# First trips of the projection and counting loops peeled, zero-count waits dropped, and the node-tile input buffer and its semaphore made single

A Trainium2 kernel in raw Bass, reviewed for correctness before it was run.

## The reference

~~~python
import numpy as np
import jax
import jax.numpy as jnp
def _softmax(x, axis=-1):
    return jax.nn.softmax(x, axis=axis)
def _gelu(x):
    return jax.nn.gelu(x, approximate=True)
def _silu(x):
    return jax.nn.silu(x)
def _sigmoid(x):
    return jax.nn.sigmoid(x)
def _layernorm(x, axis=-1, eps=1e-05):
    m = jnp.mean(x, axis=axis, keepdims=True)
    v = jnp.var(x, axis=axis, keepdims=True)
    return (x - m) / jnp.sqrt(v + eps)
def _scatter_add(tgt, idx, src, axis=0):
    return tgt.at[idx].add(src)
def _segment_sum(src, seg, n):
    return jax.ops.segment_sum(src, seg, n)
kernel_name = 'mk_gnn_resnorm_d2_gnn_r8_08a7a4'
def setup_inputs(seed: int=0):
    np.random.seed(seed)
    _w = jnp.asarray
    def _rec_inputs():
        import jax
        import jax.numpy as jnp
        _gk = jax.random.key(seed)
        x = -0.000202 + 1 * jax.random.normal(jax.random.fold_in(_gk, 1), (6250, 128), jnp.float32)
        _s = jax.random.randint(jax.random.fold_in(_gk, 2), (100000,), 0, 6250, jnp.int32)
        _d = jax.random.randint(jax.random.fold_in(_gk, 3), (100000,), 0, 6250, jnp.int32)
        _loop = jnp.arange(6250, dtype=jnp.int32)
        src = jnp.concatenate([_s, _d, _loop])
        dst = jnp.concatenate([_d, _s, _loop])
        _o = jnp.argsort(dst, stable=True)
        src = src[_o]
        dst = dst[_o]
        edge_type_3 = jax.random.randint(jax.random.fold_in(_gk, 13), (206250,), 0, 3, jnp.int32)
        edge_weight1 = jax.random.uniform(jax.random.fold_in(_gk, 14), (206250, 1), jnp.float32, 0.0, 1)
        return (x, src, dst, edge_type_3, edge_weight1)
    x, src, dst, edge_type_3, edge_weight1 = _rec_inputs()
    def _L0_gnn_setup():
        import jax, jax.numpy as jnp
        import numpy as np
        N_NODES = 6250
        N_EDGES = 37500
        INPUT_DIM = 128
        HIDDEN_DIM = 256
        NUM_HEADS = 8
        HEAD_DIM = HIDDEN_DIM // NUM_HEADS
        NUM_EDGE_TYPES = 3
        key = jax.random.key(seed)
        ks = jax.random.split(key, 12)
        s_in = 1.0 / np.sqrt(INPUT_DIM)
        s_hid = 1.0 / np.sqrt(HIDDEN_DIM)
        return {'node_features': jax.random.normal(ks[0], (N_NODES, INPUT_DIM), jnp.float32), 'edges': jax.random.randint(ks[1], (N_EDGES, 2), 0, N_NODES), 'edge_types': jax.random.randint(ks[2], (N_EDGES,), 0, NUM_EDGE_TYPES), 'Wq': jax.random.normal(ks[3], (HIDDEN_DIM, INPUT_DIM), jnp.float32) * s_in, 'bq': jax.random.normal(ks[4], (HIDDEN_DIM,), jnp.float32) * s_in, 'Wk': jax.random.normal(ks[5], (HIDDEN_DIM, INPUT_DIM), jnp.float32) * s_in, 'bk': jax.random.normal(ks[6], (HIDDEN_DIM,), jnp.float32) * s_in, 'Wv': jax.random.normal(ks[7], (HIDDEN_DIM, INPUT_DIM), jnp.float32) * s_in, 'bv': jax.random.normal(ks[8], (HIDDEN_DIM,), jnp.float32) * s_in, 'edge_emb': jax.random.normal(ks[9], (NUM_EDGE_TYPES, HIDDEN_DIM), jnp.float32), 'Wo': jax.random.normal(ks[10], (INPUT_DIM, HIDDEN_DIM), jnp.float32) * s_hid, 'bo': jax.random.normal(ks[11], (INPUT_DIM,), jnp.float32) * s_hid}
    _L0_gnn_all = _L0_gnn_setup()
    _L0_gnn_in = {k: v for k, v in _L0_gnn_all.items() if k in ('Wq', 'bq', 'Wk', 'bk', 'Wv', 'bv', 'edge_emb', 'Wo', 'bo')}
    del _L0_gnn_all
    def _L1_gnn_setup():
        import jax, jax.numpy as jnp
        import numpy as np
        N_NODES = 12500
        N_EDGES = 200000
        DIM = 128
        def _gcn_layer(x, row, col, ew, W, b):
            n = x.shape[0]
            h = x @ W.T + b
            ones = jnp.ones_like(ew)
            deg = jax.ops.segment_sum(ones, col, num_segments=n)
            dinv = jnp.where(deg > 0, deg ** (-0.5), 0.0)
            norm = dinv[row] * ew * dinv[col]
            msgs = norm[:, None] * h[row]
            return jax.ops.segment_sum(msgs, col, num_segments=n)
        key = jax.random.key(seed)
        ks = jax.random.split(key, 8)
        x = jax.random.normal(ks[0], (N_NODES, DIM), dtype=jnp.float32)
        row = jax.random.randint(ks[1], (N_EDGES,), 0, N_NODES)
        off = jax.random.randint(ks[2], (N_EDGES,), 1, N_NODES)
        col = (row + off) % N_NODES
        edge_index = jnp.stack([row, col]).astype(jnp.int64)
        edge_weight = jax.random.uniform(ks[3], (N_EDGES, 1), dtype=jnp.float32)
        s = 1.0 / np.sqrt(DIM)
        W1 = jax.random.uniform(ks[4], (DIM, DIM), jnp.float32, -s, s)
        b1 = jax.random.uniform(ks[5], (DIM,), jnp.float32, -s, s)
        W2 = jax.random.uniform(ks[6], (DIM, DIM), jnp.float32, -s, s)
        b2 = jax.random.uniform(ks[7], (DIM,), jnp.float32, -s, s)
        return {'x': x, 'edge_index': edge_index, 'edge_weight': edge_weight, 'W1': W1, 'b1': b1, 'W2': W2, 'b2': b2}
    _L1_gnn_all = _L1_gnn_setup()
    _L1_gnn_in = {k: v for k, v in _L1_gnn_all.items() if k in ('W1', 'b1', 'W2', 'b2')}
    del _L1_gnn_all
    return {'x': x, 'src': src, 'dst': dst, 'edge_type_3': edge_type_3, 'edge_weight1': edge_weight1, 'L0_gnn_Wq': _L0_gnn_in['Wq'], 'L0_gnn_bq': _L0_gnn_in['bq'], 'L0_gnn_Wk': _L0_gnn_in['Wk'], 'L0_gnn_bk': _L0_gnn_in['bk'], 'L0_gnn_Wv': _L0_gnn_in['Wv'], 'L0_gnn_bv': _L0_gnn_in['bv'], 'L0_gnn_edge_emb': _L0_gnn_in['edge_emb'], 'L0_gnn_Wo': _L0_gnn_in['Wo'], 'L0_gnn_bo': _L0_gnn_in['bo'], 'L1_gnn_W1': _L1_gnn_in['W1'], 'L1_gnn_b1': _L1_gnn_in['b1'], 'L1_gnn_W2': _L1_gnn_in['W2'], 'L1_gnn_b2': _L1_gnn_in['b2']}
def reference(x, src, dst, edge_type_3, edge_weight1, L0_gnn_Wq, L0_gnn_bq, L0_gnn_Wk, L0_gnn_bk, L0_gnn_Wv, L0_gnn_bv, L0_gnn_edge_emb, L0_gnn_Wo, L0_gnn_bo, L1_gnn_W1, L1_gnn_b1, L1_gnn_W2, L1_gnn_b2):
    import jax
    import jax.numpy as jnp
    def _L0_gnn_ref(node_features, edges, edge_types, Wq, bq, Wk, bk, Wv, bv, edge_emb, Wo, bo):
        import jax, jax.numpy as jnp
        import numpy as np
        N_NODES = 6250
        N_EDGES = 37500
        INPUT_DIM = 128
        HIDDEN_DIM = 256
        NUM_HEADS = 8
        HEAD_DIM = HIDDEN_DIM // NUM_HEADS
        NUM_EDGE_TYPES = 3
        Q = (node_features @ Wq.T + bq).reshape(-1, NUM_HEADS, HEAD_DIM)
        K = (node_features @ Wk.T + bk).reshape(-1, NUM_HEADS, HEAD_DIM)
        V = (node_features @ Wv.T + bv).reshape(-1, NUM_HEADS, HEAD_DIM)
        src = edges[:, 0]
        tgt = edges[:, 1]
        scale = 1.0 / jnp.sqrt(jnp.float32(HEAD_DIM))
        scores = jnp.einsum('ehd,egd->ehg', Q[src], K[tgt]) * scale
        attn = jax.nn.softmax(scores, axis=-1)
        msg = jnp.einsum('ehg,egd->ehd', attn, V[tgt]).reshape(-1, HIDDEN_DIM)
        msg = msg + edge_emb[edge_types]
        out_e = msg @ Wo.T + bo
        messages = jax.ops.segment_sum(out_e, src, num_segments=N_NODES)
        return messages
    def _L1_gnn_ref(x, edge_index, edge_weight, W1, b1, W2, b2):
        import jax, jax.numpy as jnp
        import numpy as np
        N_NODES = 12500
        N_EDGES = 200000
        DIM = 128
        def _gcn_layer(x, row, col, ew, W, b):
            n = x.shape[0]
            h = x @ W.T + b
            ones = jnp.ones_like(ew)
            deg = jax.ops.segment_sum(ones, col, num_segments=n)
            dinv = jnp.where(deg > 0, deg ** (-0.5), 0.0)
            norm = dinv[row] * ew * dinv[col]
            msgs = norm[:, None] * h[row]
            return jax.ops.segment_sum(msgs, col, num_segments=n)
        n = x.shape[0]
        loop = jnp.arange(n, dtype=edge_index.dtype)
        row = jnp.concatenate([edge_index[0], loop])
        col = jnp.concatenate([edge_index[1], loop])
        ew = jnp.concatenate([edge_weight[:, 0], jnp.ones((n,), x.dtype)])
        h = _gcn_layer(x, row, col, ew, W1, b1)
        h = jax.nn.relu(h)
        h = _gcn_layer(h, row, col, ew, W2, b2)
        return jax.nn.sigmoid(h)
    edge_index = jnp.stack([src, dst])
    edge_index_t = jnp.stack([src, dst], axis=1)
    x = _layernorm(x + _L0_gnn_ref(x, edge_index_t, edge_type_3, L0_gnn_Wq, L0_gnn_bq, L0_gnn_Wk, L0_gnn_bk, L0_gnn_Wv, L0_gnn_bv, L0_gnn_edge_emb, L0_gnn_Wo, L0_gnn_bo), axis=-1)
    x = _layernorm(x + _L1_gnn_ref(x, edge_index, edge_weight1, L1_gnn_W1, L1_gnn_b1, L1_gnn_W2, L1_gnn_b2), axis=-1)
    return x
_drawn_inputs = setup_inputs
def setup_inputs(seed=0):
    import zlib
    import numpy as np
    out = dict(_drawn_inputs(seed))
    spreads = {}
    factors = {'edge_weight1': 26.29,
     'L0_gnn_bq': 5.534,
     'L0_gnn_bk': 5.178,
     'L1_gnn_W1': 4.939,
     'L1_gnn_b1': 8.0,
     'L1_gnn_W2': 3.591,
     'L1_gnn_b2': 8.0}
    for name, (base, spread) in spreads.items():
        noise = np.random.default_rng([zlib.crc32(name.encode()), seed]).standard_normal(out[name].shape)
        drawn = base * np.exp(spread * noise) if base else spread * noise
        out[name] = jnp.asarray(drawn.astype(out[name].dtype))
    for name, factor in factors.items():
        out[name] = (out[name] * factor).astype(out[name].dtype)
    return out
~~~

## The kernel before

This version passed the check below.

Parts that the change does not touch are left out, as marked.

~~~python
import concourse.bass as bass
from concourse import mybir
from contextlib import ExitStack
F32, I32, BF16 = mybir.dt.float32, mybir.dt.int32, mybir.dt.bfloat16
ALU = mybir.AluOpType
ACT = mybir.ActivationFunctionType
AX = mybir.AxisListType
P = 128
N = 6250
E = 206250
NB = 49
NP = NB * P
WIN = 8
NW = NP // WIN
HI, LO = 25, 32
GT = 16
T = -(-E // (P * GT)) * GT
NG = T // GT
TC = -(-T // P)
H, D, HD = 8, 32, 256
TYPES = 3
GS = 8
NTILE = -(-(E // P + NW + (T * P - E) // P + 1) // GS) * GS
NGS = NTILE // GS
MC = -(-NTILE // P)
AW = D + TYPES
GE = 8
BIG = 1.0e30
EPS = 1e-5
PAD_SRC, PAD_DST = N + 14, NP - 1
NCH = 7
NACC = 2 * NB + 1
class Steps:
    def __init__(self, eng, sem, base=0):
        self.eng, self.sem, self.base, self.n = eng, sem, base, 0
    def do(self, ins):
        self.n += 1
        ins.then_inc(self.sem, 1)
        return self.n
    def need(self, n):
        self.eng.wait_ge(self.sem, self.base + n)
    def link(self, ins):
        self.need(self.do(ins))
def gnn_kernel(nc, x, src, dst, etype, ew, Wq, bq, Wk, bk, Wv, bv, emb, Wo, bo, W1, b1, W2, b2, out, dbg=None, stop=99):
    ctx = ExitStack()
    with ctx:
        def sb(name, shape, dt=F32):
            return ctx.enter_context(nc.sbuf_tensor(name, shape, dt))
        def sem(name):
            return ctx.enter_context(nc.semaphore(name))
        def dram(name, shape, dt=F32):
            return nc.dram_tensor(name, shape, dt).ap()
        xpad2 = dram("xpad", (NP + P, P))
        xpad = xpad2[0:NP, :]
        kv_tab = dram("kv_tab", (NP, 2 * HD))
        qt_tab = dram("qt_tab", (NW, P, WIN * H))
        win_row = dram("win_row", (TC * P * P,))
        hi_row = dram("hi_row", (TC * P * P,))
        recs = dram("recs", (NTILE * P, 4), I32)
        start_row = dram("start_row", (HI * LO,))
        map_row = dram("map_row", (P * MC,), I32)
        msg_tab = dram("msg_tab", (NP, HD))
        cnt_tab = dram("cnt_tab", (NP, TYPES))
        x1_tab = dram("x1_tab", (NP, P))
        h_tab = [dram("h1_tab", (NP, P)), dram("h2_tab", (NP, P))]
        min_row = dram("min_row", (TC * P,))
        outpad = dram("outpad", (NP, P))
        ident = sb("ident", [P, P])
        identb = sb("identb", [P, P], BF16)
        iota_i = sb("iota_i", [P, P], I32)
# ... lines 71 to 89 left out
        srcI = sb("srcI", [P, TC * P], I32)
        dinv = sb("dinv", [P, NB])
        mapsb = sb("mapsb", [1, P * MC], I32)
        arena = sb("arena", [P, NW * AW])
# ... lines 94 to 102 left out
        psum = ctx.enter_context(nc.psum_tensor("psum", [P, 8 * 512], F32))
        PS = [psum[:, 512 * i:512 * (i + 1)] for i in range(8)]
        SB = [psum[:, 0:1024], psum[:, 1024:2048]]
        PSM = PS[7].bitcast(BF16)
        FULL = E // P
        REST = E - FULL * P
        LC = TC - 1
        LROWS = FULL - LC * P
# ... lines 111 to 123 left out
        with nc.Block() as block:
            @block.gpsimd
            def _(pool):
                st = Steps(pool, s_c)
                st.do(nc.gpsimd.memset(ident[:], 0.0))
                st.do(nc.gpsimd.memset(tri[:], 1.0))
                st.do(nc.gpsimd.memset(triT[:], 1.0))
# ... lines 131 to 133 left out
                st.link(nc.gpsimd.iota(pcol_i[:], pattern=[[0, 1]], base=0, channel_multiplier=1))
                st.do(nc.gpsimd.affine_select(out=ident[:], in_=ident[:], compare_op=ALU.not_equal, fill=1.0,
                                              base=0, pattern=[[-1, P]], channel_multiplier=1))
                st.do(nc.gpsimd.affine_select(out=tri[:], in_=tri[:], compare_op=ALU.is_gt, fill=0.0,
# ... lines 138 to 142 left out
                st.do(nc.gpsimd.tensor_scalar(npcol[:], pcol[:], -1.0, None, ALU.mult))
                st.do(nc.gpsimd.tensor_copy(identb[:], ident[:]))
            NCONST = 14
            @block.sync
# ... lines 147 to 235 left out
            def _(pe):
                pe.wait_ge(s_c, NCONST)
                n = 0
                for a in (0, 1, 2, 3, "local"):
# ... lines 240 to 242 left out
                    for c in range(0, TC, 4):
                        if n >= 4:
                            pe.wait_ge(s_tc, n - 3)
                        for k in range(min(4, TC - c)):
                            frm = raw[:, 0].bitcast(F32)[:, c + k, :] if a == "local" else rawf[:, a, c + k, :]
                            last = nc.tensor.transpose(PS[n % 4][:, k * P:(k + 1) * P], frm, ident[:])
                        last.then_inc(s_tp, 1)
                        n += 1
                pe.wait_ge(s_wl, 13 * 16)
                for g in range(3):
                    pe.wait_ge(s_tc, n - 3)
                    for k in range(4):
                        i = 4 * g + k
                        if i < 10:
                            last = nc.tensor.transpose(PS[n % 4][:, k * P:(k + 1) * P], wraw[:, i, :], ident[:])
                        else:
                            last = nc.tensor.transpose(PS[n % 4][:, k * P:k * P + TYPES], wraw[0:TYPES, i, :], ident[0:TYPES, 0:TYPES])
                    last.then_inc(s_tp, 1)
                    n += 1
                pe.wait_ge(s_tc, n)
                pe.wait_ge(s_embT, 2)
                nc.tensor.matmul(PS[4][0:TYPES, 0:P], embT[:, 0, :], woT[:, 0, :], start=True, stop=False)
                nc.tensor.matmul(PS[4][0:TYPES, 0:P], embT[:, 1, :], woT[:, 1, :], start=False, stop=True).then_inc(s_ebo, 1)
        if stop == 1:
            dump(nc, ctx, dbg, [winT[:, 0:1616], localT[:, 0:1616], dstT[:, 0:1616], wT[:, 0:1616], ebo[:], widest[:]])
            return
        kvb = sb("kvb", [P, 2 * HD])
        bq4 = sb("bq4", [H, 4, D])
        bqT = sb("bqT", [P, H])
        wq4 = carve(0, H * P).rearrange("p (h r d) -> p h r d", h=H, r=4)
        xt_in = [carve(1024 + P * i, P) for i in range(2)]
        xT = carve(1280, P)
        kv_out = carve(1408, 2 * HD)
        qt_out = carve(1920, P * H)
        ohlo = [carve(3072 + 256 * i, 256, BF16).rearrange("p (t d) -> p t d", t=GT) for i in range(2)]
        ohhi = [carve(3584 + 256 * i, 200, BF16).rearrange("p (t d) -> p t d", t=GT) for i in range(2)]
        prefill = carve(4096, 2400, I32)
        startb = carve(6500, NW)
        junk = carve(7300, NW)
        tau_i = carve(8100, MC, I32)
        tau = carve(8120, MC)
        mapf = carve(8140, MC)
        map_i = carve(8160, MC, I32)
        ntile_i = carve(8200, LO, I32)
        ntile = carve(8240, LO)
        incl = carve(8280, LO)
        ones_r = carve(8320, LO)
        start = carve(8360, LO)
        carry = sb("carry", [HI, LO])
        rowmax = carve(8400, P)
        passes = sb("passes", [1, 1], I32)
        s_k2 = sem("s_kvq_consts")
        s_b2 = sem("s_biases_loaded")
        s_bqp = sem("s_bq_transposed")
        s_bqc = sem("s_bq_copied")
        s_xin = [sem(f"s_x_in{i}") for i in range(2)]
        s_xp = sem("s_x_transposed")
        s_xc = sem("s_xT_copied")
        s_kvp = sem("s_kv_product")
        s_kvc = sem("s_kv_biased")
        s_qp = sem("s_q_product")
        s_qc = sem("s_q_biased")
        s_kvs = sem("s_kv_stored")
        s_qs = sem("s_q_stored")
        s_oh = sem("s_onehots")
        s_cn = sem("s_counted")
        s_hb = sem("s_hi_base")
        s_p2 = sem("s_prefix")
# ... lines 311 to 313 left out
        s_maps = sem("s_map_stored")
        s_rp = sem("s_prefill")
        s_rps = sem("s_prefilled")
        s_tau = sem("s_tau")
        s_wm = sem("s_widest_row")
        with nc.Block() as block:
            @block.sync
            def _(sp):
                sp.dma_start(kvb[:, 0:HD], bcast_rows(bk, P, HD)).then_inc(s_b2, 16)
                sp.dma_start(kvb[:, HD:], bcast_rows(bv, P, HD)).then_inc(s_b2, 16)
                for r in range(4):
                    sp.dma_start(bq4[:, r, :], bq.rearrange("(h d) -> h d", h=H)).then_inc(s_b2, 16)
                sp.dma_start(xt_in[0], xpad[0:P, :]).then_inc(s_xin[0], 16)
                sp.wait_ge(s_rp, 4)
                for k in range(4):
                    r = NTILE * P // 4
                    sp.dma_start(recs[k * r:(k + 1) * r, :].rearrange("(p r) w -> p (r w)", p=P), prefill).then_inc(s_rps, 16)
                xnext = xpad2[P:P + NP, :]
                with sp.Fori(0, NB) as i:
                    sp.wait_ge(s_xp, i + 1)
                    sp.dma_start(xt_in[0], xnext[bass.ds(i * P, P), :]).then_inc(s_xin[0], 16)
                    sp.wait_ge(s_kvc, i + 1)
                    sp.dma_start(kv_tab[bass.ds(i * P, P), :], kv_out).then_inc(s_kvs, 16)
                    sp.wait_ge(s_qc, i * H + H)
                    sp.dma_start(qt_tab[bass.ds(i * GT, GT), :, :].rearrange("w p c -> p w c"),
                                 qt_out.rearrange("p (w c) -> p w c", w=GT)).then_inc(s_qs, 16)
                sp.wait_ge(s_xin[0], 16 * (NB + 1))
                sp.wait_ge(s_kvs, 16 * NB)
                sp.wait_ge(s_qs, 16 * NB)
                sp.wait_ge(s_p2, 6)
                sp.dma_start(start_row.rearrange("(h l) -> h l", h=HI), start[0:HI, :]).then_inc(s_st, 16)
                sp.wait_ge(s_st, 16)
                sp.dma_start(startb, bcast_rows(start_row, P, NW)).then_inc(s_stb, 16)
                sp.wait_ge(s_map, MC + 2)
                sp.dma_start(map_row.rearrange("(p c) -> p c", p=P), map_i).then_inc(s_maps, 16)
                sp.wait_ge(s_maps, 16)
                sp.dma_start(mapsb[:], map_row.unsqueeze(0)).then_inc(s_maps, 16)
                sp.wait_ge(s_maps, 32)
                sp.wait_ge(s_rps, 64)
# ... lines 353 to 356 left out
                rp.do(nc.gpsimd.memset(v[:, :, 0:1], 0))
                rp.do(nc.gpsimd.memset(v.bitcast(F32)[:, :, 1:3], -1.0))
                rp.do(nc.gpsimd.memset(v[:, :, 3:4], 0))
                rp.do(nc.gpsimd.memset(ones_r, 1.0))
                nc.gpsimd.iota(tau_i, pattern=[[1, MC]], base=0, channel_multiplier=MC).then_inc(s_tau, 1)
                pool.wait_ge(s_tau, 1)
                nc.gpsimd.tensor_copy(tau, tau_i).then_inc(s_tau, 1)
            @block.scalar
            def _(act):
                act.wait_ge(s_bqp, 1)
                nc.scalar.activation(bqT[:], PS[5][:, 0:H], ACT.Copy).then_inc(s_bqc, 1)
                act.wait_ge(s_bqc, 1)
                with act.Fori(0, NB) as i:
                    act.wait_ge(s_xp, i + 1)
                    nc.scalar.activation(xT, PS[0][:, 0:P], ACT.Copy).then_inc(s_xc, 1)
                    act.wait_ge(s_qp, i + 1)
                    act.wait_ge(s_qs, i * 16)
                    to = qt_out.rearrange("p (n h) -> p n h", h=H)
                    for h in range(H):
                        nc.scalar.activation(to[:, :, h], PS[2 + h // 4][:, (h % 4) * P:(h % 4 + 1) * P], ACT.Identity,
                                             bias=bqT[:, h:h + 1]).then_inc(s_qc, 1)
            @block.vector
            def _(dve):
                nc.vector.tensor_copy(wq4, wqkvT[:, 0, :].rearrange("p (h d) -> p h d", h=H).unsqueeze(2)
                                      .to_broadcast([P, H, 4, D])).then_inc(s_k2, 1)
                dve.wait_ge(s_b2, 6 * 16)
                with dve.Fori(0, NB) as i:
                    dve.wait_ge(s_kvp, i + 1)
                    dve.wait_ge(s_kvs, i * 16)
                    nc.vector.tensor_tensor(kv_out, PS[1][:, :], kvb[:], ALU.add).then_inc(s_kvc, 1)
                def onehots(g, b, use):
                    at = bass.ds(g * GT, GT)
                    nc.vector.tensor_tensor(ohlo[b], loT[:, at].unsqueeze(2).to_broadcast([P, GT, LO]),
                                            iota[:, 0:LO].unsqueeze(1).to_broadcast([P, GT, LO]), ALU.is_equal).then_inc(s_oh, 1)
                    nc.vector.tensor_tensor(ohhi[b], hiT[:, at].unsqueeze(2).to_broadcast([P, GT, HI]),
                                            iota[:, 0:HI].unsqueeze(1).to_broadcast([P, GT, HI]), ALU.is_equal).then_inc(s_oh, 1)
                onehots(0, 0, 0)
                with dve.Fori(0, NG // 2) as i:
                    dve.wait_ge(s_cn, i * 2)
                    onehots(i * 2 + 1, 1, None)
                    dve.wait_ge(s_cn, i * 2 + 1)
                    onehots(i * 2 + 2, 0, None)
                st = Steps(dve, s_p2)
                dve.wait_ge(s_cn, NG + 1)
                dve.wait_ge(s_rp, 4)
                st.link(nc.vector.tensor_scalar(ntile_i[0:HI, :], PS[4][0:HI, 0:LO], float(P - 1), None, ALU.add))
                st.link(nc.vector.tensor_scalar(ntile_i[0:HI, :], ntile_i[0:HI, :], 7, None, ALU.arith_shift_right))
                st.link(nc.vector.tensor_copy(ntile[0:HI, :], ntile_i[0:HI, :]))
                st.link(nc.vector.tensor_tensor_scan(incl[0:HI, :], ones_r[0:HI, :], ntile[0:HI, :], 0.0, ALU.mult, ALU.add))
                st.link(nc.vector.tensor_tensor(start[0:HI, :], incl[0:HI, :], ntile[0:HI, :], ALU.subtract))
                dve.wait_ge(s_hb, 1)
                st.link(nc.vector.tensor_scalar(start[0:HI, :], start[0:HI, :], PS[5][0:HI, 64:65], None, ALU.add))
                st.link(nc.vector.tensor_scalar(carry[:], start[0:HI, :], float(P), None, ALU.mult))
                dve.wait_ge(s_wm, 1)
# ... lines 411 to 415 left out
                mp = Steps(dve, s_map)
                for c in range(MC):
                    mp.link(nc.vector.tensor_scalar(junk, startb, tau[:, c:c + 1], 0.0, ALU.is_le, ALU.add,
                                                    accum_out=mapf[:, c:c + 1]))
                mp.link(nc.vector.tensor_scalar(mapf, mapf, -1.0, None, ALU.add))
                mp.link(nc.vector.tensor_copy(map_i, mapf))
            @block.tensor
            def _(pe):
                pe.wait_ge(s_b2, 6 * 16)
                nc.tensor.transpose(PS[5][:, 0:H], bq4[:].rearrange("h r d -> h (r d)"), ident[0:H, 0:H]).then_inc(s_bqp, 1)
                nc.tensor.transpose(PS[6][0:1, 0:P], widest[:], ident[:]).then_inc(s_wm, 1)
                pe.wait_ge(s_k2, 1)
                with pe.Fori(0, NB) as i:
                    pe.wait_ge(s_xin[0], i * 16 + 16)
                    pe.wait_ge(s_xc, i)
                    nc.tensor.transpose(PS[0][:, 0:P], xt_in[0], ident[:]).then_inc(s_xp, 1)
                    pe.wait_ge(s_xc, i + 1)
                    pe.wait_ge(s_kvc, i)
                    nc.tensor.matmul(PS[1][:, :], xT, wqkvT[:, 1:3, :].rearrange("p a f -> p (a f)"), start=True, stop=True).then_inc(s_kvp, 1)
                    pe.wait_ge(s_qc, i * H)
                    for h in range(H):
                        last = nc.tensor.matmul(PS[2 + h // 4][:, (h % 4) * P:(h % 4 + 1) * P],
                                                wq4[:, h].rearrange("p r d -> p (r d)"), xT, start=True, stop=True)
                    last.then_inc(s_qp, 1)
                nc.tensor.matmul(PS[4][0:HI, 0:LO], zero_b[:, 0:HI], zero_b[:, 0:LO], start=True, stop=False)
                def count(g, b):
                    pe.wait_ge(s_oh, g * 2 + 2)
                    for t in range(GT):
                        last = nc.tensor.matmul(PS[4][0:HI, 0:LO], ohhi[b][:, t, :], ohlo[b][:, t, :], start=False, stop=False)
                    last.then_inc(s_cn, 1)
                with pe.Fori(0, NG // 2) as i:
                    count(i * 2, 0)
                    count(i * 2 + 1, 1)
                count(NG - 1, 0)
                nc.tensor.matmul(PS[4][0:HI, 0:LO], zero_b[:, 0:HI], zero_b[:, 0:LO], start=False, stop=True).then_inc(s_cn, 1)
                pe.wait_ge(s_p2, 4)
                nc.tensor.matmul(PS[5][0:HI, 64:65], triT[0:HI, 0:HI], incl[0:HI, LO - 1:LO], start=True, stop=True).then_inc(s_hb, 1)
# ... lines 453 to 467 left out
        LG = GT + 1
# ... lines 469 to 490 left out
        s_hc = sem("s_tile_counts")
        s_h1 = sem("s_hi_onehotT")
        s_v3 = sem("s_sort_steps")
        s_lk = sem("s_bases_looked_up")
# ... lines 495 to 499 left out
        KR, KS, KM, KA = GT, GT + 3, GT + 5, GT + 15
        with nc.Block() as block:
            @block.sync
            def _(sp):
                def group(g, u, b):
                    sp.wait_ge(s_v3, (g - 2) * KA + KR) if not isinstance(g, int) or g >= 2 else None
                    sp.dma_start(win_b[b], win_row[bass.ds(g * G2, G2)].unsqueeze(0).to_broadcast([P, G2])).then_inc(s_wb[b], 16)
                    sp.wait_ge(s_h1, (g - 2) * 2 + 1) if not isinstance(g, int) or g >= 2 else None
                    sp.dma_start(hi_b[b][0:HI], hi_row[bass.ds(g * G2, G2)].unsqueeze(0).to_broadcast([HI, G2])).then_inc(s_hb3[b], 16)
                group(0, 0, 0)
                group(1, 0, 1)
                with sp.Fori(1, NG // 2) as i:
                    group(i * 2, i, 0)
                    group(i * 2 + 1, i, 1)
                group(NG - 1, 0, 0)
            @block.gpsimd
            def _(pool):
                def group(g, b):
                    pool.wait_ge(s_v3, (g + 1) * KA)
                    pool.sem_inc(s_go, 1)
                    for t in range(GT):
                        nc.gpsimd.indirect_dma_start(recs, bass.IndirectOffsetOnAxis(ap=addr[b][:, t:t + 1], axis=0),
                                                     rec[b][:, t, :], None).then_inc(s_sc[b], 16)
                with pool.Fori(0, NG // 2) as i:
                    group(i * 2, 0)
                    group(i * 2 + 1, 1)
                group(NG - 1, 0)
                pool.wait_ge(s_sc[0], 16 * GT * (NG // 2 + 1))
                pool.wait_ge(s_sc[1], 16 * GT * (NG // 2))
            @block.scalar
            def _(act):
                def group(g, i, b):
                    act.wait_ge(s_hb3[b], i * 16 + 16)
                    act.wait_ge(s_h1, g * 2)
                    nc.scalar.activation(habs[0:HI], hi_b[b][0:HI], ACT.Abs, bias=npcol[0:HI, :]).then_inc(s_h1, 1)
                    act.wait_ge(s_h1, g * 2 + 1)
                    if not isinstance(g, int) or g >= 2:
                        act.wait_ge(s_lk, g - 1)
                    nc.scalar.activation(hiT1[b][0:HI], habs[0:HI], ACT.Relu, bias=1.0, scale=-1.0).then_inc(s_h1, 1)
                group(0, 0, 0)
                group(1, 0, 1)
                with act.Fori(1, NG // 2) as i:
                    group(i * 2, i, 0)
                    group(i * 2 + 1, i, 1)
                group(NG - 1, NG // 2, 0)
                act.wait_ge(s_dgc, NG + 1)
                nc.scalar.activation(dinv[:], PS[2][:, 0:NB], ACT.Sqrt, bias=1.0).then_inc(s_sq, 1)
            @block.vector
            def _(dve):
# ... lines 549 to 563 left out
                def group(g, i, b):
                    st = Steps(dve, s_v3, g * KA)
                    col = bass.ds(g * GT, GT)
                    later = not isinstance(g, int) or g >= 2
                    if later:
                        dve.wait_ge(s_hc, g - 1)
# ... lines 570 to 574 left out
                    for t in range(GT):
                        if t:
                            st.need(t)
                        elif later or g == 1:
                            dve.wait_ge(s_v3, g * KA)
                        st.do(nc.vector.scalar_tensor_tensor(same, win_b[b][:, t * P:(t + 1) * P], winT[:, bass.ds(g * GT + t, 1)],
                                                             tri[:], ALU.is_equal, ALU.mult, accum_out=rank[b][:, t:t + 1]))
                    dve.wait_ge(s_hc, g + 1)
# ... lines 583 to 592 left out
                    nc.vector.tensor_tensor(dlo_oh[b], dloT[:, col].unsqueeze(2).to_broadcast([P, GT, P]),
                                            iota[:].unsqueeze(1).to_broadcast([P, GT, P]), ALU.is_equal).then_inc(s_dg, 1)
                    nc.vector.tensor_tensor(dhi_oh[b], dhiT[:, col].unsqueeze(2).to_broadcast([P, GT, NB]),
                                            iota[:, 0:NB].unsqueeze(1).to_broadcast([P, GT, NB]), ALU.is_equal).then_inc(s_dg, 1)
                    dve.wait_ge(s_lk, g + 1)
                    st.link(nc.vector.tensor_tensor(looked, PS[3 + b][:, :].rearrange("p (t l) -> p t l", t=GT), ohlo3[b], ALU.mult))
# ... lines 599 to 614 left out
                group(1, 0, 1)
                with dve.Fori(1, NG // 2) as i:
                    group(i * 2, i, 0)
                    group(i * 2 + 1, i, 1)
                group(NG - 1, NG // 2, 0)
                dve.wait_ge(s_sq, 1)
                si.link(nc.vector.reciprocal(dinv[:], dinv[:]))
            @block.tensor
            def _(pe):
                pe.wait_ge(s_ini, 14)
                def group(g, b):
                    pe.wait_ge(s_oh3, g * 2 + 2)
                    if not isinstance(g, int) or g >= 2:
                        pe.wait_ge(s_v3, (g - 2) * KA + KR + 1)
                    for t in range(GT):
                        last = nc.tensor.matmul(PS[b][0:HI, t * LO:(t + 1) * LO], ohhi3[b][:, t, :], ohlo3[b][:, t, :], start=True, stop=True)
                    last.then_inc(s_hc, 1)
                    pe.wait_ge(s_h1, g * 2 + 2)
                    pe.wait_ge(s_v3, g * KA + KS)
                    for t in range(GT):
# ... lines 635 to 637 left out
                    for t in range(GT):
                        last = nc.tensor.matmul(PS[2][:, 0:NB], dlo_oh[b][:, t, :], dhi_oh[b][:, t, :],
                                                start=isinstance(g, int) and g == 0 and t == 0, stop=False)
                    last.then_inc(s_dgc, 1)
                group(0, 0)
                group(1, 1)
                with pe.Fori(1, NG // 2) as i:
                    group(i * 2, 0)
                    group(i * 2 + 1, 1)
                group(NG - 1, 0)
                nc.tensor.matmul(PS[2][:, 0:LO], identb[:], zero_b[:], start=False, stop=True).then_inc(s_dgc, 1)
        if stop == 3:
            dump(nc, ctx, dbg, [dinv[:]], [(recs.rearrange("(p a) w -> p (a w)", p=P)[:, i * 2048:(i + 1) * 2048].bitcast(F32), 1 + i) for i in range(4)])
            return
        U = 2 * GS
        NBODY = NTILE // U
        NPAIR = NTILE // 2
        PAIRS = GS // 2
# ... lines 656 to 685 left out
        s_kt = sem("s_k_transposed")
        s_s = sem("s_scores")
        s_pv = sem("s_values_summed")
        s_oh4 = sem("s_group_onehots")
        s_nmt = sem("s_mask_transposed")
        s_nmc = sem("s_mask_copied")
        s_v4 = sem("s_softmax_steps")
        s_ex = sem("s_exps")
        s_ms = sem("s_messages_stored")
        s_go4 = sem("s_pool_goes_on4")
        K4 = 10
        REDUCED, SHIFTED, ADDED, SPREAD = 1, 3, 5, 10
        def ge(eng, s, v):
            if not isinstance(v, int) or v > 0:
                eng.wait_ge(s, v)
        with nc.Block() as block:
            @block.sync
            def _(sp):
                def body(i):
                    for q in range(U // 2):
                        g = i * (U // 2) + q
                        if q % PAIRS == 0:
                            grp = i * 2 + q // PAIRS
                            if not isinstance(i, int):
                                for t in range(GS):
                                    sp.wait_ge(s_kv[t], (grp - 1) * 16)
                                sp.wait_ge(s_oh4, grp - 1)
                            sp.dma_start(rec_in[q // PAIRS][:], recs[bass.ds(grp * (P * GS), P * GS), :]
                                         .rearrange("(p t) w -> p (t w)", p=P)).then_inc(s_rec[q // PAIRS], 16)
                        ws = [sp.value_load(mapsb[0:1, bass.ds(g * 2 + t, 1)], min_val=0, max_val=NW - 1) for t in range(2)]
                        ge(sp, s_bq, g - PAIRS + 1)
                        for t, w in enumerate(ws):
                            sp.dma_start(qt_in[q % PAIRS][:, t, :], qt_tab[bass.ds(w, 1), :, :].rearrange("w p c -> (w p) c")).then_inc(s_qt[q % PAIRS], 16)
                body(0)
                with sp.Fori(1, NBODY) as i:
                    body(i)
                sp.wait_ge(s_v4, NPAIR * K4 + 2)
                a3 = acc.rearrange("c (w a) -> c w a", a=AW)
# ... lines 724 to 730 left out
            def _(pool):
# ... lines 732 to 742 left out
                def group(grp, b):
                    pool.wait_ge(s_rec[b], (grp - b) * 8 + 16)
                    pool.sem_inc(s_go4, 1)
                    for t in range(GS):
                        if t % 2 == 0:
                            ge(pool, s_pv, grp * PAIRS - PAIRS + t // 2 + 1)
                            pool.sem_inc(s_go4, 1)
                        nc.gpsimd.indirect_dma_start(kv_in[t], None, kv_tab,
                                                     bass.IndirectOffsetOnAxis(ap=rec_in[b][:, 4 * t:4 * t + 1], axis=0)).then_inc(s_kv[t], 16)
                group(0, 0)
                group(1, 1)
                with pool.Fori(1, NBODY) as i:
                    group(i * 2, 0)
                    group(i * 2 + 1, 1)
            @block.scalar
            def _(act):
                def spread(g, q, uses):
                    ge(act, s_s, g - 1)
                    act.wait_ge(s_qt[q % PAIRS], uses * 32)
                    for j in range(4):
# ... lines 763 to 766 left out
                def mask(grp, b):
                    act.wait_ge(s_nmt, grp + 1)
                    ge(act, s_s, grp * PAIRS - PAIRS)
                    nc.scalar.activation(nmT[b], PSM[0:GS * WIN, 0:P], ACT.Copy).then_inc(s_nmc, 1)
                def body(i, last_body):
                    for q in range(U // 2):
                        g = i * (U // 2) + q
                        if not (last_body and q == U // 2 - 1):
                            spread(g + 1, q + 1, i * 2 + (q + 1) // PAIRS + 1)
                        act.wait_ge(s_v4, g * K4 + SHIFTED)
                        nc.scalar.activation(exs[q % 2], sc[q % 2], ACT.Exp, scale=float(D) ** -0.5).then_inc(s_ex, 1)
                        if q % PAIRS == 2 and not (last_body and q // PAIRS == 1):
                            mask(i * 2 + q // PAIRS + 1, (q // PAIRS + 1) % 2)
                act.wait_ge(s_k4, 4 + GS)
                mask(0, 0)
                spread(0, 0, 1)
                body(0, False)
                with act.Fori(1, NBODY - 1) as i:
                    body(i, False)
                body(NBODY - 1, True)
            @block.vector
            def _(dve):
# ... lines 789 to 794 left out
                sz.link(nc.vector.memset(ohpad[1], 0.0))
                def onehots(grp, b):
                    r = rec_in[b][:].bitcast(F32).rearrange("p (t w) -> p t w", w=4)
                    dve.wait_ge(s_rec[b], (grp - b) * 8 + 16)
# ... lines 799 to 805 left out
                def add_sums(st, g, q):
                    dve.wait_ge(s_pv, g + 1)
                    for t in range(2):
                        w = dve.value_load(mapsb[0:1, bass.ds(g * 2 + t, 1)], min_val=0, max_val=NW - 1)
                        to = acc[:, bass.ds(w * AW, AW)]
                        st.link(nc.vector.tensor_tensor(to, to, PS[5 + q % 2][0:C8, t * 64:t * 64 + AW], ALU.add))
                def body(i, last_body):
                    for q in range(U // 2):
                        g = i * (U // 2) + q
# ... lines 815 to 825 left out
                        assert st.n == SHIFTED
                        if isinstance(g, int) and g == 0:
                            st.link(nc.vector.memset(tiny[:], 0.0))
                            st.link(nc.vector.memset(tiny[:], 0.0))
                        else:
                            add_sums(st, g - 1, q + 1)
                        if q % PAIRS == 1 and not (last_body and q // PAIRS == 1):
                            onehots(i * 2 + q // PAIRS + 1, (q // PAIRS + 1) % 2)
                        dve.wait_ge(s_ex, g + 1)
                        st.link(nc.vector.tensor_reduce(den[:].rearrange("p (t h) -> p t h", t=2), e4.rearrange("p t g h -> p t h g"), AX.X, ALU.add))
# ... lines 836 to 843 left out
                        assert st.n == K4, st.n
                onehots(0, 0)
                body(0, False)
                with dve.Fori(1, NBODY - 1) as i:
                    body(i, False)
                body(NBODY - 1, True)
                add_sums(Steps(dve, s_v4, NPAIR * K4), NPAIR - 1, 1)
            @block.tensor
            def _(pe):
                def transposes(g, q, grp):
                    ge(pe, s_ktc, g)
                    for t in range(2):
                        slot = (2 * q + t) % GS
                        pe.wait_ge(s_kv[slot], grp * 16 + 16)
                        for half in range(2):
                            last = nc.tensor.transpose(PS[4][:, t * 256 + half * P:t * 256 + (half + 1) * P],
                                                       kv_in[slot][:, half * P:(half + 1) * P], ident[:])
                    last.then_inc(s_kt, 1)
                def scores(g, q, grp):
# ... lines 863 to 888 left out
                def mask(grp, b):
                    pe.wait_ge(s_oh4, grp + 1)
                    ge(pe, s_nmc, grp)
                    nc.tensor.transpose(PSM[:, 0:P], nm[b], identb[:]).then_inc(s_nmt, 1)
                def body(i, last_body):
                    for q in range(U // 2):
                        g = i * (U // 2) + q
# ... lines 896 to 914 left out
        CW = NCH * P
        acc1 = arena[:, 0:NACC * P]
        def finish(kind):
# ... lines 918 to 934 left out
            LN = kind != 1
            KY = {0: 2, 1: 4, 2: 3}[kind]
            KV = {0: 2 + 8 + 3, 1: 4 + 3, 2: 3 + 1 + 8}[kind]
            KX = {0: 10, 1: 4, 2: 12}[kind]
            KVAR = {0: 2 + 5, 2: 4 + 5}.get(kind)
            ACTS = {0: 6 + 1 + 2, 1: 2, 2: 2}[kind]
            NIN = {0: 3, 1: 1, 2: 2}[kind]
            NOUT = {0: 2, 1: 1, 2: 1}[kind]
            NTR = {0: 2, 1: 1, 2: 0}[kind]
            def body_sp(sp, c):
                ge(sp, s_v, c * KV)
                if kind == 0:
                    sp.dma_start(msg_in.rearrange("p (k f) -> p k f", k=NCH), rows(msg_tab, c)).then_inc(s_in, 16)
                    sp.dma_start(cnt_in, rows(cnt_tab, c)).then_inc(s_in, 16)
                    sp.dma_start(v3(xin), rows(xpad, c)).then_inc(s_in, 16)
                else:
                    sp.dma_start(v3(hin_), rows(h_tab[kind - 1], c)).then_inc(s_in, 16)
# ... lines 952 to 1047 left out
            with nc.Block() as block:
                @block.sync
                def _(sp):
                    body_sp(sp, 0)
                    with sp.Fori(1, NB // NCH) as c:
                        body_sp(sp, c)
                    sp.wait_ge(s_o, (NB // NCH) * 16 * NOUT)
                    if kind == 2:
                        sp.dma_start(out, outpad[0:N, :]).then_inc(s_out, 16)
# ... lines 1057 to 1092 left out
        def aggregate(layer):
# ... lines 1094 to 1103 left out
            NPASS = 5
            with nc.Block() as block:
# ... lines 1106 to 1110 left out
                def _(pool):
                    with pool.Fori(0, pool.value_load(passes[0:1, 0:1], min_val=1, max_val=NB)) as r:
                        with pool.Fori(0, T // U1) as i:
                            for t in range(U1):
                                n = r * T + i * U1 + t
                                u = t // GE
                                if t % GE == 0:
                                    grp = r * (T // GE) + i * 2 + u
                                    pool.wait_ge(s_mm, n + 1)
                                    nc.gpsimd.tensor_copy(idx[u], srcI[:, bass.ds(i * U1 + t, GE)]).then_inc(s_ix, 1)
                                    pool.wait_ge(s_ix, grp + 1)
                                pool.wait_ge(s_mm, n + 1)
                                pool.sem_inc(s_go1, 1)
                                nc.gpsimd.indirect_dma_start(rows_in[t % 8], None, h_tab[layer],
                                                             bass.IndirectOffsetOnAxis(ap=idx[u][:, t % GE:t % GE + 1], axis=0)).then_inc(s_g[t % 8], 16)
                @block.vector
                def _(dve):
# ... lines 1128 to 1191 left out
def dump(nc, ctx, dbg, aps, drams=()):
    s = ctx.enter_context(nc.semaphore("s_dbg"))
# ... lines 1194 to 1204 left out
def kernel(**inputs):
# ... lines 1206 to 1213 left out
    for name in names:
# ... lines 1215 to 1218 left out
        args.append(nc.dram_tensor("in_" + name, a.shape, mybir.dt.from_np(a.dtype), kind="ExternalInput").ap())
    out = nc.dram_tensor("out", (N, P), F32, kind="ExternalOutput").ap()
# ... lines 1221 to 1223 left out
~~~

## The change

The second phase loads each 128-node tile, transposes it, forms the K/V and Q tables, and then counts edges per window. The change writes trip 0 of its loops outside `Fori`, so that the shared helper `ge` can leave out waits for a count of zero, and it does the same for one ScalarE wait in the sort phase. The input tile and its semaphore become single objects, because only element 0 of each pair was used. `ge` moves to the top of the kernel so that every phase can call it, and an unused argument of `onehots` goes away.

~~~diff
--- before.py
+++ after.py
@@ -49,8 +49,11 @@
         def sem(name):
             return ctx.enter_context(nc.semaphore(name))
         def dram(name, shape, dt=F32):
             return nc.dram_tensor(name, shape, dt).ap()
+        def ge(eng, s, v):
+            if not isinstance(v, int) or v > 0:
+                eng.wait_ge(s, v)
         xpad2 = dram("xpad", (NP + P, P))
         xpad = xpad2[0:NP, :]
         kv_tab = dram("kv_tab", (NP, 2 * HD))
         qt_tab = dram("qt_tab", (NW, P, WIN * H))
@@ -269,9 +272,9 @@
         kvb = sb("kvb", [P, 2 * HD])
         bq4 = sb("bq4", [H, 4, D])
         bqT = sb("bqT", [P, H])
         wq4 = carve(0, H * P).rearrange("p (h r d) -> p h r d", h=H, r=4)
-        xt_in = [carve(1024 + P * i, P) for i in range(2)]
+        xt_in = carve(1024, P)
         xT = carve(1280, P)
         kv_out = carve(1408, 2 * HD)
         qt_out = carve(1920, P * H)
         ohlo = [carve(3072 + 256 * i, 256, BF16).rearrange("p (t d) -> p t d", t=GT) for i in range(2)]
@@ -294,9 +297,9 @@
         s_k2 = sem("s_kvq_consts")
         s_b2 = sem("s_biases_loaded")
         s_bqp = sem("s_bq_transposed")
         s_bqc = sem("s_bq_copied")
-        s_xin = [sem(f"s_x_in{i}") for i in range(2)]
+        s_xin = sem("s_x_in")
         s_xp = sem("s_x_transposed")
         s_xc = sem("s_xT_copied")
         s_kvp = sem("s_kv_product")
         s_kvc = sem("s_kv_biased")
@@ -322,23 +325,26 @@
                 sp.dma_start(kvb[:, 0:HD], bcast_rows(bk, P, HD)).then_inc(s_b2, 16)
                 sp.dma_start(kvb[:, HD:], bcast_rows(bv, P, HD)).then_inc(s_b2, 16)
                 for r in range(4):
                     sp.dma_start(bq4[:, r, :], bq.rearrange("(h d) -> h d", h=H)).then_inc(s_b2, 16)
-                sp.dma_start(xt_in[0], xpad[0:P, :]).then_inc(s_xin[0], 16)
+                sp.dma_start(xt_in, xpad[0:P, :]).then_inc(s_xin, 16)
                 sp.wait_ge(s_rp, 4)
                 for k in range(4):
                     r = NTILE * P // 4
                     sp.dma_start(recs[k * r:(k + 1) * r, :].rearrange("(p r) w -> p (r w)", p=P), prefill).then_inc(s_rps, 16)
                 xnext = xpad2[P:P + NP, :]
-                with sp.Fori(0, NB) as i:
+                def body(i):
                     sp.wait_ge(s_xp, i + 1)
-                    sp.dma_start(xt_in[0], xnext[bass.ds(i * P, P), :]).then_inc(s_xin[0], 16)
+                    sp.dma_start(xt_in, xnext[bass.ds(i * P, P), :]).then_inc(s_xin, 16)
                     sp.wait_ge(s_kvc, i + 1)
                     sp.dma_start(kv_tab[bass.ds(i * P, P), :], kv_out).then_inc(s_kvs, 16)
                     sp.wait_ge(s_qc, i * H + H)
                     sp.dma_start(qt_tab[bass.ds(i * GT, GT), :, :].rearrange("w p c -> p w c"),
                                  qt_out.rearrange("p (w c) -> p w c", w=GT)).then_inc(s_qs, 16)
-                sp.wait_ge(s_xin[0], 16 * (NB + 1))
+                body(0)
+                with sp.Fori(1, NB) as i:
+                    body(i)
+                sp.wait_ge(s_xin, 16 * (NB + 1))
                 sp.wait_ge(s_kvs, 16 * NB)
                 sp.wait_ge(s_qs, 16 * NB)
                 sp.wait_ge(s_p2, 6)
                 sp.dma_start(start_row.rearrange("(h l) -> h l", h=HI), start[0:HI, :]).then_inc(s_st, 16)
@@ -365,38 +371,47 @@
             def _(act):
                 act.wait_ge(s_bqp, 1)
                 nc.scalar.activation(bqT[:], PS[5][:, 0:H], ACT.Copy).then_inc(s_bqc, 1)
                 act.wait_ge(s_bqc, 1)
-                with act.Fori(0, NB) as i:
+                def body(i):
                     act.wait_ge(s_xp, i + 1)
                     nc.scalar.activation(xT, PS[0][:, 0:P], ACT.Copy).then_inc(s_xc, 1)
                     act.wait_ge(s_qp, i + 1)
-                    act.wait_ge(s_qs, i * 16)
+                    ge(act, s_qs, i * 16)
                     to = qt_out.rearrange("p (n h) -> p n h", h=H)
                     for h in range(H):
                         nc.scalar.activation(to[:, :, h], PS[2 + h // 4][:, (h % 4) * P:(h % 4 + 1) * P], ACT.Identity,
                                              bias=bqT[:, h:h + 1]).then_inc(s_qc, 1)
+                body(0)
+                with act.Fori(1, NB) as i:
+                    body(i)
             @block.vector
             def _(dve):
                 nc.vector.tensor_copy(wq4, wqkvT[:, 0, :].rearrange("p (h d) -> p h d", h=H).unsqueeze(2)
                                       .to_broadcast([P, H, 4, D])).then_inc(s_k2, 1)
                 dve.wait_ge(s_b2, 6 * 16)
-                with dve.Fori(0, NB) as i:
+                def kv_bias(i):
                     dve.wait_ge(s_kvp, i + 1)
-                    dve.wait_ge(s_kvs, i * 16)
+                    ge(dve, s_kvs, i * 16)
                     nc.vector.tensor_tensor(kv_out, PS[1][:, :], kvb[:], ALU.add).then_inc(s_kvc, 1)
-                def onehots(g, b, use):
+                kv_bias(0)
+                with dve.Fori(1, NB) as i:
+                    kv_bias(i)
+                def onehots(g, b):
                     at = bass.ds(g * GT, GT)
                     nc.vector.tensor_tensor(ohlo[b], loT[:, at].unsqueeze(2).to_broadcast([P, GT, LO]),
                                             iota[:, 0:LO].unsqueeze(1).to_broadcast([P, GT, LO]), ALU.is_equal).then_inc(s_oh, 1)
                     nc.vector.tensor_tensor(ohhi[b], hiT[:, at].unsqueeze(2).to_broadcast([P, GT, HI]),
                                             iota[:, 0:HI].unsqueeze(1).to_broadcast([P, GT, HI]), ALU.is_equal).then_inc(s_oh, 1)
-                onehots(0, 0, 0)
-                with dve.Fori(0, NG // 2) as i:
-                    dve.wait_ge(s_cn, i * 2)
-                    onehots(i * 2 + 1, 1, None)
+                onehots(0, 0)
+                def two_groups(i):
+                    ge(dve, s_cn, i * 2)
+                    onehots(i * 2 + 1, 1)
                     dve.wait_ge(s_cn, i * 2 + 1)
-                    onehots(i * 2 + 2, 0, None)
+                    onehots(i * 2 + 2, 0)
+                two_groups(0)
+                with dve.Fori(1, NG // 2) as i:
+                    two_groups(i)
                 st = Steps(dve, s_p2)
                 dve.wait_ge(s_cn, NG + 1)
                 dve.wait_ge(s_rp, 4)
                 st.link(nc.vector.tensor_scalar(ntile_i[0:HI, :], PS[4][0:HI, 0:LO], float(P - 1), None, ALU.add))
@@ -424,20 +439,23 @@
                 pe.wait_ge(s_b2, 6 * 16)
                 nc.tensor.transpose(PS[5][:, 0:H], bq4[:].rearrange("h r d -> h (r d)"), ident[0:H, 0:H]).then_inc(s_bqp, 1)
                 nc.tensor.transpose(PS[6][0:1, 0:P], widest[:], ident[:]).then_inc(s_wm, 1)
                 pe.wait_ge(s_k2, 1)
-                with pe.Fori(0, NB) as i:
-                    pe.wait_ge(s_xin[0], i * 16 + 16)
-                    pe.wait_ge(s_xc, i)
-                    nc.tensor.transpose(PS[0][:, 0:P], xt_in[0], ident[:]).then_inc(s_xp, 1)
+                def body(i):
+                    pe.wait_ge(s_xin, i * 16 + 16)
+                    ge(pe, s_xc, i)
+                    nc.tensor.transpose(PS[0][:, 0:P], xt_in, ident[:]).then_inc(s_xp, 1)
                     pe.wait_ge(s_xc, i + 1)
-                    pe.wait_ge(s_kvc, i)
+                    ge(pe, s_kvc, i)
                     nc.tensor.matmul(PS[1][:, :], xT, wqkvT[:, 1:3, :].rearrange("p a f -> p (a f)"), start=True, stop=True).then_inc(s_kvp, 1)
-                    pe.wait_ge(s_qc, i * H)
+                    ge(pe, s_qc, i * H)
                     for h in range(H):
                         last = nc.tensor.matmul(PS[2 + h // 4][:, (h % 4) * P:(h % 4 + 1) * P],
                                                 wq4[:, h].rearrange("p r d -> p (r d)"), xT, start=True, stop=True)
                     last.then_inc(s_qp, 1)
+                body(0)
+                with pe.Fori(1, NB) as i:
+                    body(i)
                 nc.tensor.matmul(PS[4][0:HI, 0:LO], zero_b[:, 0:HI], zero_b[:, 0:LO], start=True, stop=False)
                 def count(g, b):
                     pe.wait_ge(s_oh, g * 2 + 2)
                     for t in range(GT):
@@ -529,9 +547,9 @@
             @block.scalar
             def _(act):
                 def group(g, i, b):
                     act.wait_ge(s_hb3[b], i * 16 + 16)
-                    act.wait_ge(s_h1, g * 2)
+                    ge(act, s_h1, g * 2)
                     nc.scalar.activation(habs[0:HI], hi_b[b][0:HI], ACT.Abs, bias=npcol[0:HI, :]).then_inc(s_h1, 1)
                     act.wait_ge(s_h1, g * 2 + 1)
                     if not isinstance(g, int) or g >= 2:
                         act.wait_ge(s_lk, g - 1)
@@ -694,11 +712,8 @@
         s_ms = sem("s_messages_stored")
         s_go4 = sem("s_pool_goes_on4")
         K4 = 10
         REDUCED, SHIFTED, ADDED, SPREAD = 1, 3, 5, 10
-        def ge(eng, s, v):
-            if not isinstance(v, int) or v > 0:
-                eng.wait_ge(s, v)
         with nc.Block() as block:
             @block.sync
             def _(sp):
                 def body(i):
~~~

## The check

The check is the build for the chip, then a run in the instruction-level simulator with its race detector on. The run must end, and the outputs must be finite and agree with the reference within bounds. The ways it can end:

A. it passes
B. a data race: two accesses to the same memory (SBUF, PSUM or DRAM) that nothing orders, a PSUM bank conflict among them
C. a semaphore race: a wait that different increments can meet, or an increment or clear that is not ordered with a wait and can change what the wait sees
D. deadlock or hang: instructions wait on each other for ever, whether the build finds the cycle, the simulator stops, or the run times out
E. NaN or inf turns up in an output or on the way
F. wrong values: finite, but they differ from the reference by more than the check allows
G. a read of memory that was never written or still holds another tile's data, or an access out of bounds
H. the build refuses the kernel: no space, an operand or instruction that the hardware rules do not allow, or a check of the builder such as low-precision accumulation
I. the chip stops the program with an error

## The review, before the run

**Dropped waits.** `ge` skips a wait only when the value is a Python int and not positive. Inside `Fori` the value is a loop expression, so the wait is still emitted. The waits dropped at trip 0 are `s_qs`, `s_kvs`, `s_cn`, `s_xc`, `s_kvc`, `s_qc` and, for g = 0, `s_h1`. Each asked for at least 0, which was always true and ordered nothing.

**`xt_in`.** SP writes it and PE reads it.
- The first load gives `s_xin` = 16, and PE's `body(0)` waits for `i * 16 + 16` = 16.
- SP refills only after `wait_ge(s_xp, i + 1)`, when the transpose has finished reading. One load is in flight at a time, so no partial increments mix.
- Loads are 1 + 1 + 48 = 50, which matches `16 * (NB + 1)` = 800.
- The address is still `carve(1024, P)`. The old second slot, 1152 to 1279, is now idle.

**`PS[0]` and `xT`.** ACT copies after `s_xp` reaches i+1. PE rewrites `PS[0]` only after `s_xc` reaches i. The rewrite of `xT` follows a transpose that PE issues after the previous trip's products. ACT has also waited for the previous `s_qp`, which the last of those products raises. This is the same order as before.

**`PS[1]` and `kv_out`.** DVE waits for `s_kvp` i+1, and from trip 1 for `s_kvs` 16·i. PE waits for `s_kvc` i before it writes `PS[1]` again. At trip 0 `kv_out` has no earlier user. The preceding `wq4` copy writes 0 to 1023, away from 1408.

**`PS[2]`, `PS[3]` and `qt_out`.** There are eight increments of `s_qc` per trip. SP waits for i·8+8, PE for i·8, and ACT for `s_qs` 16·i. At trip 0 nothing in this block has used `qt_out`. `bqT` is ordered by `wait_ge(s_bqc, 1)` before `body(0)`.

**Trip counts.** NB = 49 gives one peeled trip plus `Fori(1, 49)`, so 49 on all four engines. The final waits for `16 * NB` on `s_kvs` and `s_qs` are met.

**One-hots.** T = 1616 and NG = 101, so NG // 2 = 50.
- `onehots(0, 0)` comes first. `two_groups(0)` makes groups 1 and 2, and trips 1 to 49 make groups 3 to 100.
- That is 202 increments of `s_oh`, and `count(100, 0)` waits for 202.
- Group 1 uses the untouched buffer 1, so it needs no wait. Group 2 reuses buffer 0 after `wait_ge(s_cn, i * 2 + 1)` = 1, when count 0 has finished.
- PE's count loop is unchanged and raises `s_cn` to NG + 1 in total.

**Deadlock.** Per-engine order is the same as in the unpeeled program. DVE still finishes all K/V biases before it makes one-hots, and PE finishes its projection loop before it counts.

**Sort phase.** Group 0 of ACT loses only the wait for zero. Group 1 still waits for `s_h1` ≥ 2, which covers the reuse of `habs`.

**Shapes and builder.** Integer starts to `bass.ds` are already used, for example in `group(0, 0, 0)` and `recs[bass.ds(grp * (P * GS), P * GS), :]`. The peeled DMAs and matmuls have the same shapes, and each projection matmul keeps `start=True, stop=True`.

**Scope.** `ge` is defined before all its users, including `finish`. All visible uses of `xt_in[0]`, `s_xin[0]` and the three-argument `onehots` are converted. The later `onehots(grp, b)` is a separate local function.

**Numerics and initialisation.** The same arithmetic runs on the same rows. The extra last prefetch still reads the padded rows of `xpad2`.

**Least trusted.** A leftover index on `xt_in` or `s_xin` in the unshown lines would fail at build. The peeled `qt_tab` store, now at a static offset, is the other candidate. Its three dimensions (128, 16, 64) match on both sides.

Chances: A 94%, B 1%, C 1%, D 1%, E 0.5%, F 0.5%, G 0.5%, H 1%, I 0.5%.

Forecast: A

## The result

The version passed the check.

## Which parts matter

Each of these was run through the same check:

- the change without its part at lines 298 to 334 (from `s_xin = [sem(f"s_x_in{i}") for i in range(2)]`) of the kernel before: was refused by the build ("AssertionError: in_.size() = 16384, out.size() = 128 in_.shape = (128, 128), out.shape = (128,) /   line 1236, in kernel: gnn_kernel(nc, *args, out) /   line 323, in gnn_kernel: @block.sync")

## Why

**The dropped waits ordered nothing.** `ge` emits no wait only under the negation of `if not isinstance(v, int) or v > 0:`, which means a Python int of 0 or less. At trip 0 the affected counts are all 0: `i * 16` on `s_qs` and `s_kvs`, `i * 2` on `s_cn`, `i` on `s_xc` and `s_kvc`, `i * H` on `s_qc`, and `g * 2` on `s_h1`. Inside `Fori` the value is a loop expression, so the wait stays. The wait that protects one-hot buffer 0 is `dve.wait_ge(s_cn, i * 2 + 1)`. It asks for 1 at trip 0 and was left unconditional.

**`xt_in` with one semaphore.** The old code used only element 0 of both lists, so one buffer and one semaphore carry the same traffic.
- PE reads after `pe.wait_ge(s_xin, i * 16 + 16)`.
- SP refills after `sp.wait_ge(s_xp, i + 1)`, which the transpose raises when it is done.
- One load is therefore in flight at a time. The Trainium skill's page "DMA: Bandwidth & Descriptors" warns that two loads in flight on one semaphore can satisfy a wait too early. That condition does not arise here.
- Loads number 1 + 1 + 48 = 50, so the last wait, `16 * (NB + 1)` = 800, is met.

**Reused outputs.** From trip 1, DVE waits for the previous K/V store through `s_kvs`, and ACT waits for the previous Q store through `s_qs`. PE waits on `s_kvc` and `s_qc` before it rewrites `PS[1]` to `PS[3]`.

**Trip counts.** Every peeled loop pairs one direct call with a `Fori` that starts at 1.
- The projection runs 49 trips on SP, ACT, DVE and PE.
- `onehots(0, 0)` and the 50 calls of `two_groups` make 2 + 50 · 4 = 202 increments of `s_oh`, and `count(NG - 1, 0)` waits for 100 · 2 + 2 = 202.

**Slips that would break it (not run).**
- If PE kept `Fori(0, NB)` after `body(0)`, its second pass over `i` = 0 would wait for 16, which is already reached. It could then read `xt_in` while the refill is in flight, since nothing would order the two.
- If `dve.wait_ge(s_cn, i * 2 + 1)` were removed, group 2's one-hots could overwrite buffer 0 while count 0 still reads it.
- If `ge` had stayed at its old place, the second phase would call it before its definition had executed.

**What the partial run shows.** One part was left out, lines 298 to 334 of the kernel before: the single `s_xin`, the first load, the head of SP's loop and its refill load. The build then refused the kernel with `in_.shape = (128, 128), out.shape = (128,)` at `@block.sync`. The cause follows from the code. `xt_in` was already one access pattern, `carve(1024, P)`, so the old `xt_in[0]` no longer picks a buffer. It picks one row of 128 elements, against the 128 × 128 source `xpad[0:P, :]`. The first such use is `sp.dma_start(xt_in[0], xpad[0:P, :])`.

**What the evidence does not settle.** That run stopped at a shape assertion, so it shows only that the new declaration of `xt_in` cannot stand with the old SP load. It says nothing about peeling SP's loop. The peels on ACT, DVE and PE, the dropped waits and the move of `ge` were not left out one by one. The kernel before passed with the zero waits and the unpeeled loops, so neither was needed for this check.

## On a chip

No run on a chip is shown, so the pass leaves the chip's own timing and semaphore behaviour open. The load order on `xt_in` rests on the code, which keeps one load in flight on `s_xin`. The waits that remain count from zero, so they assume that the semaphores start at zero, which the skill's DMA page requires of a DMA semaphore at its first use; the dropped waits for zero would not have checked this.

## The review in hindsight

The review forecast A, and that was right. Two steps decided it: the finding that every wait dropped at trip 0 "asked for at least 0, which was always true and ordered nothing", and the trip counts worked out as one peeled trip plus `Fori(1, 49)` and 202 increments of `s_oh` against a wait for 202.

It also named where a slip would show, saying that a leftover index on `xt_in` or `s_xin` "would fail at build". The run without the SP part confirms this for `xt_in`: the build refused it on shapes. For `s_xin` it stays untested, because that run put the list back, so `s_xin[0]` was a valid index at SP's loads.

One remark is wider than the code shown. "At trip 0 `kv_out` has no earlier user" is closed only within this block, since `kv_out` comes from `carve`, whose other uses in the earlier phase are in lines not printed. The conclusion does not depend on it, because the dropped wait for zero would not have protected such a use.

## What to carry to other kernels

When a list of buffers becomes a single one, find every place that still indexes it: indexing an access pattern selects a row, and here a leftover `[0]` was refused by the build on a shape mismatch. When a first trip is peeled, recount increments against waits on every engine, and check that each wait dropped is for 0 or less. When a pair of DMA semaphores becomes one, confirm that only one transfer on it is in flight or that each wait counts every transfer in flight on it, since the skill's DMA page shows that overlapping transfers can otherwise meet a wait early.
